# A change to a kernel

A Trainium2 kernel in Tile for eight cores. Each change is traced through the code before it is run; then its result is given, and at the end why.

## The inputs

From the reference program:

~~~python
kernel_name = 'mk_flamingo_gated_d1_seqx_r4_7cdfb2'
~~~

The reference program's inputs, by name, type and shape, before any split over the cores:

~~~text
x: bfloat16 [8, 512, 256]
ctx_512: bfloat16 [8, 512, 128]
g_xattn: bfloat16 [1]
g_ffn: bfloat16 [1]
L0_xattn_Wq: bfloat16 [256, 1024]
L0_xattn_Wk: bfloat16 [128, 1024]
L0_xattn_Wv: bfloat16 [128, 1024]
L0_xattn_Wo: bfloat16 [1024, 256]
L0_xattn_bo: bfloat16 [256]
L0_ffn_gate_w: bfloat16 [8, 256]
L0_ffn_expert_w: bfloat16 [8, 256, 256]
L0_ffn_expert_b: bfloat16 [8, 256]
~~~

## The kernel

This version passes the check below. Lines that stand in the diff are not repeated here, as marked.

~~~python
from contextlib import ExitStack
from concourse import mybir
from concourse.masks import make_identity
F32 = mybir.dt.float32
BF = mybir.dt.bfloat16
ACTF = mybir.ActivationFunctionType
ALU = mybir.AluOpType
ET = mybir.EngineType
NT = 4
# ... lines 10 to 16 stand in the diff
def kernel(tc, ins, outs):
    nc = tc.nc
    out = outs[0]
    with ExitStack() as st:
        cst = st.enter_context(tc.tile_pool(name="cst", bufs=1))
        wk = st.enter_context(tc.tile_pool(name="wk", bufs=2))
        pp = st.enter_context(tc.tile_pool(name="pp", bufs=4))
        psS = st.enter_context(tc.psum_pool(name="psS", bufs=2))
        psM = st.enter_context(tc.psum_pool(name="psM", bufs=4))
        x_sb = cst.tile([128, NT, 256], BF, name="x_sb")
        c_sb = cst.tile([128, NT, 128], BF, name="c_sb")
        wqa = cst.tile([128, 2, 512], BF, name="wqa")
        wqb = cst.tile([128, 2, 512], BF, name="wqb")
        wkk = cst.tile([128, 1024], BF, name="wkk")
        wv = cst.tile([128, 1024], BF, name="wv")
        wo = cst.tile([128, 8, 256], BF, name="wo")
        ew = cst.tile([128, 2, 256], BF, name="ew")
        ewc = cst.tile([128, 2, 256], BF, name="ewc")
        wmine = cst.tile([128, 2, 256], BF, name="wmine")
        WeT = cst.tile([128, 8, 2, 256], BF, name="WeT")
        gw = cst.tile([8, 256], BF, name="gw")
        gwc = cst.tile([8, 256], BF, name="gwc")
        eb = cst.tile([128, 256], BF, name="eb")
        bo = cst.tile([128, 256], BF, name="bo")
        gg = cst.tile([128, 2], BF, name="gg")
# ... lines 42 to 47 stand in the diff
        Q0 = [cst.tile([128, 128], BF, name=f"Q0{p}") for p in range(NP)]
        KT = [cst.tile([128, 512], BF, name=f"KT{p}") for p in range(NP)]
        QT = [cst.tile([128, 384], BF, name=f"QT{p}") for p in range(NP)]
        gT = cst.tile([128, 2, 16], BF, name="gT")
        bot = cst.tile([128, 256], F32, name="bot")
        xb = cst.tile([128, NT, 256], F32, name="xb")
        rall = cst.tile([128, NT, H], F32, name="rall")
        cbbs = [cst.tile([128, 128], BF, name=f"cbb{i}") for i in range(2)]
        every = [cst.tile([128, 8, 256], BF, name=f"every{t}") for t in range(NT)]
        ys = [cst.tile([128, 256], BF, name=f"y{t}") for t in range(NT)]
        On = [cst.tile([128, H, 64], BF, name=f"On{t}") for t in range(NT)]
        ones = cst.tile([128, 1], BF, name="ones")
        okr = cst.tile([128, 2, NT * H], F32, name="okr")
        okb = cst.tile([128, 1], BF, name="okb")
        cnt = cst.tile([1, 32], BF, name="cnt")
        flags = cst.tile([1, 8, 32], BF, name="flags")
# ... lines 64 to 76 stand in the diff
        nc.sync.dma_start(out=wqb[:], in_=wqr[:, :, 512:1024])
        nc.sync.dma_start(out=ew[:], in_=ins["L0_ffn_expert_w"][0].rearrange("(h p) l -> p h l", p=128))
# ... lines 79 to 89 stand in the diff
        for _ in range(30):
            nc.tensor.matmul(warm[:], lhsT=dmy[:], rhs=dmy[:], start=True, stop=True)
        def evac(eng, dst, src):
            if eng == "A":
                nc.scalar.copy(dst, src)
            else:
# ... lines 96 to 203 stand in the diff
            q = Q0[p][rows, :] if nt == 0 else QT[p][rows, (nt - 1) * 128:nt * 128]
            s = psS.tile([128, 512], F32, name="s2", tag="s")
            nc.tensor.matmul(s[:], lhsT=q, rhs=KT[p][rows, :], start=True, stop=True)
            nm = wk.tile([128, 1], F32, name="nm2")
            l = wk.tile([128, 1], F32, name="l2")
            t = pp.tile([128, 512], BF, name="P2", tag="P")
            u = pp.tile([128, NT, 128], BF, name="PT2", tag="P")
            nc.vector.tensor_reduce(nm[:], s[:], mybir.AxisListType.X, ALU.max)
            nc.vector.tensor_scalar(nm[:], nm[:], -0.125, None, ALU.mult)
            nc.scalar.activation(t[:], s[:], ACTF.Exp, bias=nm[:], scale=0.125, accum_out=l[:])
            ps = mtile([128, NT, 128], BF, "ps")
            for m in range(NT):
                nc.tensor.transpose(ps[:, m, :], t[:, m * 128:(m + 1) * 128], ident[:])
            nc.vector.tensor_copy(u[:], ps[:])
            o = mtile([128, 64], F32, "o")
            for m in range(NT):
# ... lines 220 to 449 stand in the diff
            with tc.collective(replica_groups=[list(range(8))], shared_outs=[e[:] for e in every], sems=NT) as c2:
                for nt in range(NT):
# ... lines 452 to 465 stand in the diff
~~~

## The check

Each version is built for the chip and then run in the instruction-level simulator with its race detector on. The run must end, and the outputs must be finite and agree with the reference within bounds. A version can fail by a data race, a semaphore race, a deadlock, NaN or inf, wrong values, a read of memory that it has not written, or a refusal by the build. The simulator fills memory that was never written with NaN and refuses most reads of bytes that still belong to an earlier tile. Tile gives a tile its slot at its first write; tiles of one tag take their slots in the order in which the code first writes them, while other ready work may be reordered; a deadlock over slots is found when the kernel is built.

## Change 1, to the kernel above

~~~diff
--- before.py
+++ after.py
@@ -10,7 +10,33 @@
 H = 16
 NP = 8
 R_MIN, R_MAX = 1e-15, 1e15
-GROUPS = [(0, 2), (2, 4), (4, 6), (6, 8)]
+ACT_EXPERTS = [(7,), (7,), (7,), (4, 5, 6, 7)]
+ORDER = """
+st.3 st.1 ct st.2 ce.A st.0 K.6 ve.1 ve.0 K.1 pw.1 Ke.6.D K.7 Ke.1.A K.5 Ke.7.D pw.0 K.0 Ke.5.A
+V.1.1 xh.1 Ke.0.A K.2 xh.2 xt.1 xh.3 Ve.1.1.A xt.2 xe.1.D Ke.2.D xe.2.A xt.3 K.3 tg xe.3.A K.4 bot
+gc Ke.3.A V.3.1 Q.4.1 Ke.4.A Ve.3.1.D Q.7.1 xb.3 Qe.4.1.A Q.1.1 xh.0 Qe.7.1.A xb.2 cen.0 Q.0.1
+Qe.1.1.A Q.2.1 xb.0 Qe.0.1.A cen.1 Q.5.1 Qe.2.1.A xb.1 Q.6.1 Qe.5.1.D V.0.0 Qe.6.1.A V.2.0 Ve.0.0.D
+V.2.1 Ve.2.0.A wt S.13 Ve.2.1.D V.0.1 E.13 we xt.0 Q.3.1 Ve.0.1.D ws V.1.0 Qe.3.1.A S.8 xe.0.D
+Ve.1.0.D Q.4.0 E.8 Q.6.0 Q.0.0 Qe.4.0.D S.12 Qe.6.0.D Qe.0.0.D Q.5.0 E.12 Q.7.0 Q.1.0 Qe.5.0.D S.4
+Qe.7.0.D Qe.1.0.D Q.2.0 V.3.0 E.4 Qe.2.0.D S.0 Ve.3.0.D Q.3.0 gt E.0 AV.12 Qe.3.0.D S.5 ge AV.13 E.5
+S.1 R.1.2 AV.8 AV.0 E.1 S.2 OT.1.2 AV.4 E.2 OE.1.2.D S.3 AV.1 E.3 AV.5 R.0.0 S.6 AV.2 R.0.2 E.6
+OT.0.0 S.7 OE.0.0.D AV.3 E.7 AV.6 R.0.1 S.9 OT.0.2 E.9 AV.7 OE.0.2.D OT.0.1 S.10 R.0.3 W.0.0
+OE.0.1.A E.10 OT.0.3 W.0.1 OE.0.3.D W.0.2 W.0.3 S.11 X.0 S.14 E.11 AV.9 XS.0 XT.0 AV.10 XE.0.D E.14
+PW.0 S.15 XF.0 LG.0 R.1.0 AV.11 TR.0 E.15 F.0.0 RT.0 F.0.1 R.1.1 RE.0 S.16 CB.0 OT.1.1 E.16 S.19
+OE.1.1.D CC.0 F.0.2 FA.0.0 E.19 FA.0.1 AV.14 AV.15 FA.0.2 CT.0 S.23 CE.0 S.20 FA.0.3 E.23 F.0.3
+R.1.3 OT.1.0 FA.0.4 FB.0.7 OT.1.3 S.21 OE.1.0.D E.20 FA.0.5 W.1.0 OE.1.3.D W.1.1 FA.0.6 W.1.2 E.21
+W.1.3 BI.0 TM.0.7 X.1 S.17 Y.0 S.22 E.17 AV.16 XS.1 SD.0 XT.1 AV.20 AV.21 XE.1.D E.22 PW.1 XF.1
+AV.17 LG.1 S.18 R.2.2 TR.1 F.1.0 E.18 R.2.0 AV.22 RT.1 OT.2.2 AV.23 OE.2.2.A S.29 RE.1 R.2.3 AV.18
+E.29 AV.19 CB.1 OT.2.3 OT.2.0 S.24 OE.2.3.D CC.1 OE.2.0.A FA.1.0 S.27 E.24 W.2.0 R.2.1 F.1.1 FA.1.1
+E.27 OT.2.1 S.28 FA.1.2 F.1.2 OE.2.1.D FA.1.3 E.28 W.2.1 FA.1.4 W.2.2 W.2.3 FA.1.5 CT.1 F.1.3 CE.1
+X.2 BI.1 S.25 FB.1.7 FA.1.6 S.26 XS.2 E.25 TM.1.7 XT.2 AV.28 XE.2.D AV.29 PW.2 Y.1 E.26 LG.2 S.30
+XF.2 SD.1 AV.24 R.3.2 TR.2 AV.25 E.30 AV.26 RT.2 AV.27 S.31 R.3.0 RE.2 F.2.0 E.31 CB.2 AV.30 R.3.1
+OT.3.2 CC.2 OE.3.2.A AV.31 FA.2.0 OT.3.1 OT.3.0 R.3.3 OE.3.1.A OE.3.0.A F.2.1 FA.2.1 GD W.3.0 OT.3.3
+CT.2 FA.2.2 W.3.1 OE.3.3.A W.3.2 CE.2 FA.2.3 GM W.3.3 F.2.3 GE X.3 GS F.2.2 XS.3 FB.2.7 XT.3 XE.3.A
+XF.3 PW.3 LG.3 F.3.2 FA.2.4 TR.3 RT.3 F.3.0 FA.2.5 RE.3 BI.2 TM.2.7 GR F.3.3 F.3.1 CB.3 FA.2.6
+FB.3.4 CC.3 FA.3.0 FB.3.6 CT.3 Y.2 FB.3.7 FA.3.1 FB.3.5 SD.2 CE.3 FA.3.2 BI.3 TM.3.4 TM.3.5 FA.3.3
+TM.3.6 TM.3.7 Y.3 SD.3
+"""
 def input_shard_spec():
     c = ("core_a", "core_b", "hbm")
     return {"x": (c, None, None), "ctx_512": (c, None, None), "L0_ffn_expert_w": (c, None, None)}
@@ -42,6 +68,7 @@
         ident = cst.tile([128, 128], BF, name="ident")
         mhalf = cst.tile([128, 1], F32, name="mhalf")
         V1 = cst.tile([128, NT, H, 66], BF, name="V1")
+        junk = cst.tile([128, 1], F32, name="junk")
         tg = cst.tile([128, 2], F32, name="tg")
         cT = cst.tile([128, 512], BF, name="cT")
         xT = cst.tile([128, 2, 512], BF, name="xT")
@@ -64,13 +91,15 @@
         mn = cst.tile([1, 1], F32, name="mn")
         redo = cst.tile([1, 1], mybir.dt.int32, name="redo")
         main = st.enter_context(ExitStack())
-        main.enter_context(tc.manual_schedule(engines={ET.SP}))
-        nc.gpsimd.memset(eb[:], 0.0)
+        pro = main.enter_context(ExitStack())
+        pro.enter_context(tc.manual_schedule(engines={ET.PE, ET.Activation, ET.DVE, ET.Pool, ET.SP}))
+        nc.gpsimd.memset(mhalf[:], -0.5)
         wqr = ins["L0_xattn_Wq"].rearrange("(k p) f -> p k f", p=128)
         nc.sync.dma_start(out=x_sb[:], in_=ins["x"][0].rearrange("(t p) f -> p t f", p=128))
         nc.scalar.dma_start(out=c_sb[:], in_=ins["ctx_512"][0].rearrange("(p t) f -> p t f", t=NT))
         nc.sync.dma_start(out=wkk[:], in_=ins["L0_xattn_Wk"][:, :])
         nc.scalar.dma_start(out=wqa[:], in_=wqr[:, :, 0:512])
+        nc.scalar.activation(junk[:], mhalf[:], ACTF.Exp)
         nc.sync.dma_start(out=wv[:], in_=ins["L0_xattn_Wv"][:, :])
         nc.sync.dma_start(out=gg[:, 0:1], in_=ins["g_xattn"][:].partition_broadcast(128))
         nc.sync.dma_start(out=gg[:, 1:2], in_=ins["g_ffn"][:].partition_broadcast(128))
@@ -79,11 +108,13 @@
         nc.sync.dma_start(out=gw[:], in_=ins["L0_ffn_gate_w"][:, :])
         nc.sync.dma_start(out=bo[:], in_=ins["L0_xattn_bo"][:].partition_broadcast(128))
         nc.sync.dma_start(out=wo[:], in_=ins["L0_xattn_Wo"].rearrange("(k p) f -> p k f", p=128))
-        nc.sync.dma_start(out=eb[0:8, :], in_=ins["L0_ffn_expert_b"][:, :])
         dmy = cst.tile([128, 128], BF, name="dmy")
         nc.vector.memset(dmy[:], 0.0)
         make_identity(nc, ident[:])
-        nc.gpsimd.memset(mhalf[:], -0.5)
+        nc.gpsimd.memset(eb[:], 0.0)
+        for c in cbbs:
+            nc.gpsimd.memset(c[:], 0.0)
+        nc.sync.dma_start(out=eb[0:8, :], in_=ins["L0_ffn_expert_b"][:, :])
         nc.gpsimd.memset(ones[:], 1.0)
         nc.gpsimd.memset(V1[:, :, :, 64:66], 1.0)
         warm = psS.tile([128, 128], F32, name="warm", tag="s")
@@ -96,108 +127,243 @@
                 nc.vector.tensor_copy(dst, src)
         def mtile(shape, dt, name):
             return psM.tile(shape, dt, name=name, tag="m")
-        def ctxT(eng):
-            ps = mtile([128, 512], BF, "ps")
-            for t in range(NT):
-                nc.tensor.transpose(ps[:, t * 128:(t + 1) * 128], c_sb[:, t, :], ident[:])
-            evac(eng, cT[:], ps[:])
-        lnb = {}
+        def mtile(shape, dt, name):
+            return psM.tile(shape, dt, name=name, tag="m")
+        main.enter_context(tc.manual_schedule(engines={ET.PE, ET.Activation, ET.DVE, ET.Pool, ET.SP}))
+        cc = main.enter_context(tc.collective(replica_groups=[list(range(8))], shared_outs=[e[:] for e in every] + [flags[:], WeT[:]], sems=NT + 2))
+        def send(nt, cc=cc):
+            cc.remote_dma_broadcast_einops(every[nt][:], ys[nt][:], remote_sem=cc.sems[nt], repeat="R p f -> S p R f")
+            cc.wait_inc(cc.sems[nt], 16, acquire=[every[nt][:]])
+            nc.sync.dma_start(out=out[:, nt * 128:(nt + 1) * 128, :].rearrange("r p f -> p r f"), in_=every[nt][:])
         mvs = cst.tile([128, NT, 2], F32, name="mvs")
         ves = cst.tile([128, NT], F32, name="ves")
         rss = cst.tile([128, NT], F32, name="rss")
-        def ln1_stats(t):
-            st6 = cst.tile([128, 6], F32, name=f"st6{t}")
-            nc.vector.bn_stats(st6[:], x_sb[:, t, :])
-            nc.vector.bn_aggr(mvs[:, t, :], st6[:])
-        def ln1_rstd(a, b):
-            nc.vector.tensor_scalar(ves[:, a:b], mvs[:, a:b, 1], 1e-5, None, ALU.add)
-            nc.gpsimd.tensor_tensor(rss[:, a:b], ves[:, a:b], mhalf[:].to_broadcast([128, b - a]), ALU.pow)
-        def ln1_xh(t):
-            xh = cst.tile([128, 256], BF, name=f"xh{t}")
-            nc.vector.tensor_scalar(xh[:], x_sb[:, t, :], mvs[:, t, 0:1], rss[:, t:t + 1], ALU.subtract, ALU.mult)
-            lnb[t] = xh
-        def ln1_xt(t, eng):
-            xh = lnb[t]
-            ps = mtile([128, 2, 128], BF, "ps")
-            for k in range(2):
-                nc.tensor.transpose(ps[:, k, :], xh[:, k * 128:(k + 1) * 128], ident[:])
-            evac(eng, xT[:, :, t * 128:(t + 1) * 128], ps[:])
-        def kproj(p, eng="D"):
-            ps = mtile([128, 512], F32, "ps")
-            nc.tensor.matmul(ps[:], lhsT=wkk[:, p * 128:(p + 1) * 128], rhs=cT[:], start=True, stop=True)
-            evac(eng, KT[p][:], ps[:])
-        def qproj(p, part, eng):
-            lo, hi = (0, 128) if part == 0 else (128, 512)
-            ps = mtile([128, hi - lo], F32, "ps")
-            w = wqa if p < 4 else wqb
-            o = (p % 4) * 128
-            for k in range(2):
-                nc.tensor.matmul(ps[:], lhsT=w[:, k, o:o + 128], rhs=xT[:, k, lo:hi], start=k == 0, stop=k == 1)
-            evac(eng, (Q0 if part == 0 else QT)[p][:], ps[:])
-        def vproj(m, hf, eng):
-            ps = mtile([128, 8, 64], F32, "ps")
-            nc.tensor.matmul(ps[:], lhsT=cT[:, m * 128:(m + 1) * 128], rhs=wv[:, hf * 512:(hf + 1) * 512], start=True, stop=True)
-            evac(eng, V1[:, m, hf * 8:(hf + 1) * 8, 0:64], ps[:])
+        L = {}
+        def evac(eng, dst, src):
+            if eng == "A":
+                nc.scalar.copy(dst, src)
+            else:
+                nc.vector.tensor_copy(dst, src)
         def center(dst, src, n):
             st6 = wk.tile([128, 6], F32, name="cst6")
             mv = wk.tile([128, 2], F32, name="cmv")
             nc.vector.bn_stats(st6[0:n, :], src)
             nc.vector.bn_aggr(mv[0:n, :], st6[0:n, :])
             nc.vector.tensor_scalar(dst, src, mv[0:n, 0:1], None, ALU.subtract)
-        def wet():
-            for oh in range(2):
-                center(ewc[:, oh, :], ew[:, oh, :], 128)
-            ps = mtile([128, 2, 2, 128], BF, "ps")
+        def s_st(t):
+            st6 = cst.tile([128, 6], F32, name=f"st6{t}")
+            nc.vector.bn_stats(st6[:], x_sb[:, t, :])
+            nc.vector.bn_aggr(mvs[:, t, :], st6[:])
+        def s_ve(q):
+            a, b = (0, 1) if q == 0 else (1, NT)
+            nc.vector.tensor_scalar(ves[:, a:b], mvs[:, a:b, 1], 1e-5, None, ALU.add)
+        def s_pw(q):
+            a, b = (0, 1) if q == 0 else (1, NT)
+            nc.gpsimd.tensor_tensor(rss[:, a:b], ves[:, a:b], mhalf[:].to_broadcast([128, b - a]), ALU.pow)
+        def s_xh(t):
+            L["xh", t] = xh = cst.tile([128, 256], BF, name=f"xh{t}")
+            nc.vector.tensor_scalar(xh[:], x_sb[:, t, :], mvs[:, t, 0:1], rss[:, t:t + 1], ALU.subtract, ALU.mult)
+        def s_xt(t):
+            L["xt", t] = ps = mtile([128, 2, 128], BF, "ps")
+            for k in range(2):
+                nc.tensor.transpose(ps[:, k, :], L["xh", t][:, k * 128:(k + 1) * 128], ident[:])
+        def s_xe(t, eng):
+            evac(eng, xT[:, :, t * 128:(t + 1) * 128], L["xt", t][:])
+        def s_ct():
+            L["ct"] = ps = mtile([128, 512], BF, "ps")
+            for t in range(NT):
+                nc.tensor.transpose(ps[:, t * 128:(t + 1) * 128], c_sb[:, t, :], ident[:])
+        def s_ce(eng):
+            evac(eng, cT[:], L["ct"][:])
+        def s_K(p):
+            L["K", p] = ps = mtile([128, 512], F32, "ps")
+            nc.tensor.matmul(ps[:], lhsT=wkk[:, p * 128:(p + 1) * 128], rhs=cT[:], start=True, stop=True)
+        def s_Ke(p, eng):
+            evac(eng, KT[p][:], L["K", p][:])
+        def s_Q(p, part):
+            lo, hi = (0, 128) if part == 0 else (128, 512)
+            L["Q", p, part] = ps = mtile([128, hi - lo], F32, "ps")
+            w = wqa if p < 4 else wqb
+            o = (p % 4) * 128
+            for k in range(2):
+                nc.tensor.matmul(ps[:], lhsT=w[:, k, o:o + 128], rhs=xT[:, k, lo:hi], start=k == 0, stop=k == 1)
+        def s_Qe(p, part, eng):
+            evac(eng, (Q0 if part == 0 else QT)[p][:], L["Q", p, part][:])
+        def s_V(m, hf):
+            L["V", m, hf] = ps = mtile([128, 8, 64], F32, "ps")
+            nc.tensor.matmul(ps[:], lhsT=cT[:, m * 128:(m + 1) * 128], rhs=wv[:, hf * 512:(hf + 1) * 512], start=True, stop=True)
+        def s_Ve(m, hf, eng):
+            evac(eng, V1[:, m, hf * 8:(hf + 1) * 8, 0:64], L["V", m, hf][:])
+        def s_cen(oh):
+            center(ewc[:, oh, :], ew[:, oh, :], 128)
+        def s_wt():
+            L["wt"] = ps = mtile([128, 2, 2, 128], BF, "ps")
             for k in range(2):
                 for oh in range(2):
                     nc.tensor.transpose(ps[:, k, oh, :], ewc[:, oh, k * 128:(k + 1) * 128], ident[:])
-            evac("D", wmine[:], ps[:].rearrange("p k o l -> p k (o l)"))
+        def s_we():
+            nc.vector.tensor_copy(wmine[:], L["wt"][:].rearrange("p k o l -> p k (o l)"))
+        def s_ws():
             cc.remote_dma_broadcast_einops(WeT[:], wmine[:], remote_sem=cc.sems[NT + 1], repeat="R p k f -> S p R k f")
             cc.wait_inc(cc.sems[NT + 1], 16, acquire=[WeT[:]])
-        def gate():
+        def s_gc():
             center(gwc[:], gw[:], 8)
-            ps = mtile([128, 2, 8], BF, "ps")
+        def s_gt():
+            L["gt"] = ps = mtile([128, 2, 8], BF, "ps")
             for k in range(2):
                 nc.tensor.transpose(ps[:, k, :], gwc[:, k * 128:(k + 1) * 128], ident[0:8, 0:8])
-            evac("D", gT[:, :, 0:8], ps[:])
-            nc.vector.tensor_scalar(gT[:, :, 8:16], ps[:], -1.0, None, ALU.mult)
-        def xbias():
+        def s_ge():
+            nc.vector.tensor_copy(gT[:, :, 0:8], L["gt"][:])
+            nc.vector.tensor_scalar(gT[:, :, 8:16], L["gt"][:], -1.0, None, ALU.mult)
+        def s_tg():
+            nc.scalar.activation(tg[:], gg[:], ACTF.Tanh)
+        def s_bot():
             nc.gpsimd.tensor_scalar(bot[:], bo[:], tg[:, 0:1], None, ALU.mult)
-            for t in range(NT):
-                nc.gpsimd.tensor_tensor(xb[:, t, :], x_sb[:, t, :], bot[:], ALU.add)
-        S, P, O = {}, {}, {}
-        def scores(i):
+        def s_xb(t):
+            nc.gpsimd.tensor_tensor(xb[:, t, :], x_sb[:, t, :], bot[:], ALU.add)
+        def s_S(i):
             nt, p = divmod(i, NP)
-            s = psS.tile([128, 2, NT, 128], F32, name="s", tag="s")
+            L["S", i] = s = psS.tile([128, 2, NT, 128], F32, name="s", tag="s")
             q = Q0[p][:, :] if nt == 0 else QT[p][:, (nt - 1) * 128:nt * 128]
             for m in range(NT):
                 for a in range(2):
                     nc.tensor.matmul(s[:, a, m, :], lhsT=KT[p][a * 64:(a + 1) * 64, m * 128:(m + 1) * 128],
                                      rhs=q[a * 64:(a + 1) * 64, :], start=True, stop=True)
-            S[i] = s
-        def expo(i):
-            t = pp.tile([128, 2, NT, 128], BF, name="P", tag="P")
-            nc.scalar.activation(t[:], S.pop(i)[:], ACTF.Exp, scale=0.125)
-            P[i] = t
-        def av(i):
+        def s_E(i):
+            L["P", i] = t = pp.tile([128, 2, NT, 128], BF, name="P", tag="P")
+            nc.scalar.activation(t[:], L["S", i][:], ACTF.Exp, scale=0.125)
+        def s_AV(i):
             nt, p = divmod(i, NP)
-            g = next(k for k, (a, b) in enumerate(GROUPS) if a <= p < b)
-            p0, p1 = GROUPS[g]
-            if p == p0:
-                O[nt, g] = psM.tile([128, 4, 65], F32, name="o", tag="m")
-            o = O[nt, g]
-            t = P.pop(i)
+            if p % 2 == 0:
+                L["O", nt, p // 2] = psM.tile([128, 4, 65], F32, name="o", tag="m")
+            o = L["O", nt, p // 2]
             for a in range(2):
                 h = 2 * p + a
                 for m in range(NT):
-                    nc.tensor.matmul(o[:, h - 2 * p0, :], lhsT=t[:, a, m, :], rhs=V1[:, m, h, 0:65],
+                    nc.tensor.matmul(o[:, h % 4, :], lhsT=L["P", i][:, a, m, :], rhs=V1[:, m, h, 0:65],
                                      start=m == 0, stop=m == NT - 1)
-            if p == p1 - 1:
-                nh = 2 * (p1 - p0)
-                r = rall[:, nt, 2 * p0:2 * p1]
-                nc.vector.reciprocal(r, o[:, 0:nh, 64])
-                nc.vector.tensor_tensor(On[nt][:, 2 * p0:2 * p1, :], o[:, 0:nh, 0:64],
-                                        r.unsqueeze(2).to_broadcast([128, nh, 64]), ALU.mult)
+        def s_R(nt, g):
+            o = L["O", nt, g]
+            r = rall[:, nt, 4 * g:4 * g + 4]
+            nc.vector.reciprocal(r, o[:, :, 64])
+            nc.vector.tensor_tensor(On[nt][:, 4 * g:4 * g + 4, :], o[:, :, 0:64],
+                                    r.unsqueeze(2).to_broadcast([128, 4, 64]), ALU.mult)
+        def s_OT(nt, g):
+            if ("OT", nt) not in L:
+                L["OT", nt] = cst.tile([128, 8, 128], BF, name=f"OT{nt}")
+            L["ot", nt, g] = ps = mtile([128, 2, 128], BF, "ps")
+            for j in range(2):
+                k = 2 * g + j
+                nc.tensor.transpose(ps[:, j, :], On[nt][:, 2 * k:2 * k + 2, :], ident[:])
+        def s_OE(nt, g, eng):
+            evac(eng, L["OT", nt][:, 2 * g:2 * g + 2, :], L["ot", nt, g][:])
+        def s_W(nt, g):
+            if g == 0:
+                L["W", nt] = mtile([128, 256], F32, "wops")
+            for k in (2 * g, 2 * g + 1):
+                nc.tensor.matmul(L["W", nt][:], lhsT=L["OT", nt][:, k, :], rhs=wo[:, k, :], start=k == 0, stop=k == 7)
+        def s_X(nt):
+            L["x1b", nt] = x1b = wk.tile([128, 256], BF, name="x1b")
+            nc.vector.scalar_tensor_tensor(x1b[:], L["W", nt][:], tg[:, 0:1], xb[:, nt, :], ALU.mult, ALU.add)
+        def s_XS(nt):
+            st6 = wk.tile([128, 6], F32, name="st6b")
+            mv = wk.tile([128, 2], F32, name="mvb")
+            L["ve", nt] = ve = wk.tile([128, 1], F32, name="veb")
+            nc.vector.bn_stats(st6[:], L["x1b", nt][:])
+            nc.vector.bn_aggr(mv[:], st6[:])
+            nc.vector.tensor_scalar(ve[:], mv[:, 1:2], 1e-5, None, ALU.add)
+        def s_XF(nt):
+            L["acc", nt] = x1 = wk.tile([128, 256], F32, name="x1")
+            nc.vector.scalar_tensor_tensor(x1[:], L["W", nt][:], tg[:, 0:1], xb[:, nt, :], ALU.mult, ALU.add)
+        def s_PW(nt):
+            L["rstd", nt] = rstd = wk.tile([128, 1], F32, name="rstdb")
+            nc.gpsimd.tensor_tensor(rstd[:], L["ve", nt][:], mhalf[:], ALU.pow)
+        def s_XT(nt):
+            L["xt2", nt] = ps = mtile([128, 2, 128], BF, "ps")
+            for k in range(2):
+                nc.tensor.transpose(ps[:, k, :], L["x1b", nt][:, k * 128:(k + 1) * 128], ident[:])
+        def s_XE(nt, eng):
+            L["x2T", nt] = x2T = wk.tile([128, 2, 128], BF, name="x2T")
+            evac(eng, x2T[:], L["xt2", nt][:])
+        def s_LG(nt):
+            L["lg", nt] = lg = mtile([128, 16], F32, "lg")
+            for k in range(2):
+                nc.tensor.matmul(lg[:], lhsT=L["x2T", nt][:, k, :], rhs=gT[:, k, :], start=k == 0, stop=k == 1)
+        def s_RT(nt):
+            lg, rstd = L["lg", nt], L["rstd", nt]
+            L["lgs", nt] = lgs = wk.tile([128, 8], F32, name="lgs")
+            L["mx", nt] = mx = wk.tile([128, 8], F32, name="mx")
+            L["nm", nt] = nm = wk.tile([128, 1], F32, name="nm")
+            nc.vector.tensor_scalar(lgs[:], lg[:, 0:8], rstd[:], None, ALU.mult)
+            nc.vector.tensor_reduce(nm[:], lg[:, 8:16], mybir.AxisListType.X, ALU.min)
+            nc.vector.max(mx[:], lgs[:])
+            nc.vector.tensor_scalar(nm[:], nm[:], rstd[:], None, ALU.mult)
+        def s_TR(nt):
+            L["tr", nt] = tr = wk.tile([128, 1], F32, name="tr")
+            nc.gpsimd.tensor_tensor(tr[:], tg[:, 1:2], L["rstd", nt][:], ALU.mult)
+        def s_RE(nt):
+            L["ex", nt] = ex = wk.tile([128, 8], F32, name="ex")
+            L["se", nt] = se = wk.tile([128, 1], F32, name="se")
+            nc.scalar.activation(ex[:], L["lgs", nt][:], ACTF.Exp, bias=L["nm", nt][:], accum_out=se[:])
+        def s_CB(nt):
+            L["rs", nt] = rs = wk.tile([128, 1], F32, name="rsr")
+            L["mk", nt] = mk = wk.tile([128, 8], F32, name="mk")
+            L["cb", nt] = cb = wk.tile([128, 8], F32, name="cb")
+            nc.vector.reciprocal(rs[:], L["se", nt][:])
+            nc.vector.scalar_tensor_tensor(mk[:], L["lgs", nt][:], L["mx", nt][:, 1:2], L["ex", nt][:], ALU.is_ge, ALU.mult)
+            nc.vector.tensor_scalar(cb[:], mk[:], rs[:], L["tr", nt][:], ALU.mult, ALU.mult)
+        def s_CC(nt):
+            nc.gpsimd.tensor_scalar(cbbs[nt % 2][:, 0:8], L["mk", nt][:], L["rs", nt][:], tg[:, 1:2], ALU.mult, ALU.mult)
+        def s_CT(nt):
+            L["ct", nt] = ps = mtile([128, 128], BF, "ps")
+            nc.tensor.transpose(ps[:], cbbs[nt % 2][:], ident[:])
+        def s_CE(nt):
+            L["cbT", nt] = cbT = wk.tile([128, 128], BF, name="cbT")
+            nc.vector.tensor_copy(cbT[:], L["ct", nt][:])
+        def s_F(nt, g):
+            if nt == NT - 1 and g >= 2:
+                ps = psS.tile([128, 2, 256], F32, name="sf", tag="s")
+            else:
+                ps = mtile([128, 2, 256], F32, "ps")
+            for k in range(2):
+                nc.tensor.matmul(ps[:], lhsT=L["x2T", nt][:, k, :], rhs=WeT[:, 2 * g:2 * g + 2, k, :], start=k == 0, stop=k == 1)
+            L["f", nt, g] = ps
+        def s_FA(nt, e):
+            nxt = wk.tile([128, 256], F32, name=f"acc{e % 2}")
+            nc.vector.scalar_tensor_tensor(nxt[:], L["f", nt, e // 2][:, e % 2, :], L["cb", nt][:, e:e + 1], L["acc", nt][:],
+                                           ALU.mult, ALU.add)
+            L["acc", nt] = nxt
+        def s_FB(nt, e):
+            L["tmp", nt, e] = tmp = wk.tile([128, 256], BF, name=f"tmp{e}")
+            nc.scalar.activation(tmp[:], L["f", nt, e // 2][:, e % 2, :], ACTF.Copy, scale=L["cb", nt][:, e:e + 1])
+        def s_BI(nt):
+            L["y", nt] = yp = mtile([128, 256], F32, "yp")
+            nc.tensor.matmul(yp[:], lhsT=L["cbT", nt][:], rhs=eb[:], start=True, stop=not ACT_EXPERTS[nt])
+        def s_TM(nt, e):
+            nc.tensor.matmul(L["y", nt][:], lhsT=ident[:], rhs=L["tmp", nt, e][:], start=False, stop=e == ACT_EXPERTS[nt][-1])
+        def s_Y(nt):
+            nc.vector.tensor_tensor(ys[nt][:], L["y", nt][:], L["acc", nt][:], ALU.add)
+        def s_SD(nt):
+            send(nt)
+        def s_GD():
+            r = rall[:].rearrange("p t h -> p (t h)")
+            nc.vector.tensor_scalar(okr[:, 0, :], r, R_MIN, None, ALU.is_ge)
+            nc.vector.scalar_tensor_tensor(okr[:, 1, :], r, R_MAX, okr[:, 0, :], ALU.is_le, ALU.mult)
+            nc.vector.tensor_reduce(okb[:], okr[:, 1, :], mybir.AxisListType.X, ALU.min)
+        def s_GM():
+            L["gm"] = ps = mtile([1, 1], F32, "ps")
+            nc.tensor.matmul(ps[:], lhsT=okb[:], rhs=ones[:], start=True, stop=True)
+        def s_GE():
+            nc.vector.tensor_copy(cnt[:], L["gm"][:].to_broadcast([1, 32]))
+        def s_GS():
+            cc.remote_dma_broadcast_einops(flags[:], cnt[:], remote_sem=cc.sems[NT], repeat="R p f -> S p R f")
+            cc.wait_inc(cc.sems[NT], 16, acquire=[flags[:]])
+        def s_GR():
+            nc.vector.tensor_reduce(mn[:], flags[:], mybir.AxisListType.XY, ALU.min)
+            nc.vector.tensor_scalar(redo[:], mn[:], 127.5, None, ALU.is_lt)
+        steps = {k[2:]: f for k, f in locals().items() if k.startswith("s_")}
+        def step(name, *a):
+            steps[name](*a)
         def safe_head(nt, h):
             p, a = divmod(h, 2)
             rows = slice(a * 64, (a + 1) * 64)
@@ -220,230 +386,9 @@
                 nc.tensor.matmul(o[:], lhsT=u[:, m, :], rhs=V1[:, m, h, 0:64], start=m == 0, stop=m == NT - 1)
             nc.vector.reciprocal(l[:], l[:])
             nc.vector.tensor_scalar(On[nt][:, h, :], o[:], l[:], None, ALU.mult)
-        D = {}
-        def post_ot(nt, g):
-            if g == 0:
-                D[nt, "OT"] = wk.tile([128, 8, 128], BF, name="OT")
-            OT = D[nt, "OT"]
-            ps = mtile([128, 2, 128], BF, "ps")
-            for j in range(2):
-                k = 2 * g + j
-                nc.tensor.transpose(ps[:, j, :], On[nt][:, 2 * k:2 * k + 2, :], ident[:])
-            evac("D", OT[:, 2 * g:2 * g + 2, :], ps[:])
-        def post_wo(nt, k0, k1):
-            OT = D[nt, "OT"]
-            if k0 == 0:
-                D[nt, "wo"] = mtile([128, 256], F32, "wops")
-            ps = D[nt, "wo"]
-            for k in range(k0, k1):
-                nc.tensor.matmul(ps[:], lhsT=OT[:, k, :], rhs=wo[:, k, :], start=k == 0, stop=k == 7)
-        def post_x1(nt):
-            ps = D[nt, "wo"]
-            x1 = wk.tile([128, 256], F32, name="x1")
-            x1b = wk.tile([128, 256], BF, name="x1b")
-            nc.vector.scalar_tensor_tensor(x1b[:], ps[:], tg[:, 0:1], xb[:, nt, :], ALU.mult, ALU.add)
-            st6 = wk.tile([128, 6], F32, name="st6b")
-            mv = wk.tile([128, 2], F32, name="mvb")
-            rstd = wk.tile([128, 1], F32, name="rstdb")
-            ve = wk.tile([128, 1], F32, name="veb")
-            nc.vector.bn_stats(st6[:], x1b[:])
-            nc.vector.bn_aggr(mv[:], st6[:])
-            nc.vector.tensor_scalar(ve[:], mv[:, 1:2], 1e-5, None, ALU.add)
-            nc.gpsimd.tensor_tensor(rstd[:], ve[:], mhalf[:], ALU.pow)
-            nc.vector.scalar_tensor_tensor(x1[:], ps[:], tg[:, 0:1], xb[:, nt, :], ALU.mult, ALU.add)
-            D[nt, "x1"], D[nt, "x1b"], D[nt, "rstd"] = x1, x1b, rstd
-        def post_xt(nt, eng="D"):
-            x1b = D[nt, "x1b"]
-            ps = mtile([128, 2, 128], BF, "ps")
-            for k in range(2):
-                nc.tensor.transpose(ps[:, k, :], x1b[:, k * 128:(k + 1) * 128], ident[:])
-            x2T = wk.tile([128, 2, 128], BF, name="x2T")
-            evac(eng, x2T[:], ps[:])
-            D[nt, "x2T"] = x2T
-        def post_logits(nt):
-            x2T = D[nt, "x2T"]
-            lg = mtile([128, 16], F32, "lg")
-            for k in range(2):
-                nc.tensor.matmul(lg[:], lhsT=x2T[:, k, :], rhs=gT[:, k, :], start=k == 0, stop=k == 1)
-            lgs = wk.tile([128, 8], F32, name="lgs")
-            mx = wk.tile([128, 8], F32, name="mx")
-            nm = wk.tile([128, 1], F32, name="nm")
-            ex = wk.tile([128, 8], F32, name="ex")
-            se = wk.tile([128, 1], F32, name="se")
-            tr = wk.tile([128, 1], F32, name="tr")
-            rstd = D[nt, "rstd"]
-            nc.vector.tensor_scalar(lgs[:], lg[:, 0:8], rstd[:], None, ALU.mult)
-            nc.vector.tensor_reduce(nm[:], lg[:, 8:16], mybir.AxisListType.X, ALU.min)
-            nc.vector.max(mx[:], lgs[:])
-            nc.vector.tensor_scalar(nm[:], nm[:], rstd[:], None, ALU.mult)
-            nc.gpsimd.tensor_tensor(tr[:], tg[:, 1:2], rstd[:], ALU.mult)
-            D[nt, "r"] = lgs, mx, nm, ex, se, tr
-        def post_rexp(nt):
-            lgs, mx, nm, ex, se, tr = D[nt, "r"]
-            nc.scalar.activation(ex[:], lgs[:], ACTF.Exp, bias=nm[:], accum_out=se[:])
-        def post_comb(nt):
-            lgs, mx, nm, ex, se, tr = D[nt, "r"]
-            rs = wk.tile([128, 1], F32, name="rsr")
-            mk = wk.tile([128, 8], F32, name="mk")
-            cb = wk.tile([128, 8], F32, name="cb")
-            nc.vector.reciprocal(rs[:], se[:])
-            nc.vector.scalar_tensor_tensor(mk[:], lgs[:], mx[:, 1:2], ex[:], ALU.is_ge, ALU.mult)
-            nc.vector.tensor_scalar(cb[:], mk[:], rs[:], tr[:], ALU.mult, ALU.mult)
-            nc.gpsimd.tensor_scalar(cbbs[nt % 2][:, 0:8], mk[:], rs[:], tg[:, 1:2], ALU.mult, ALU.mult)
-            D[nt, "cb"] = cb
-            D[nt, "acc"] = D[nt, "x1"]
-        def post_cbt(nt):
-            ps = mtile([128, 128], BF, "ps")
-            nc.tensor.transpose(ps[:], cbbs[nt % 2][:], ident[:])
-            cbT = wk.tile([128, 128], BF, name="cbT")
-            evac("D", cbT[:], ps[:])
-            D[nt, "cbT"] = cbT
-        def post_bias(nt):
-            ps = mtile([128, 256], F32, "ps")
-            nc.tensor.matmul(ps[:], lhsT=D[nt, "cbT"][:], rhs=eb[:], start=True, stop=True)
-            nc.vector.tensor_tensor(ys[nt][:], ps[:], D[nt, "acc"][:], ALU.add)
-        def post_ffn_mm(nt, g):
-            x2T = D[nt, "x2T"]
-            ps = mtile([128, 2, 256], F32, "ps")
-            for k in range(2):
-                nc.tensor.matmul(ps[:], lhsT=x2T[:, k, :], rhs=WeT[:, 2 * g:2 * g + 2, k, :], start=k == 0, stop=k == 1)
-            D[nt, "f", g] = ps
-        def post_ffn_acc(nt, g):
-            ps, cb, acc = D[nt, "f", g], D[nt, "cb"], D[nt, "acc"]
-            for j in range(2):
-                e = 2 * g + j
-                nxt = wk.tile([128, 256], F32, name="acc")
-                nc.vector.scalar_tensor_tensor(nxt[:], ps[:, j, :], cb[:, e:e + 1], acc[:], ALU.mult, ALU.add)
-                acc = nxt
-            D[nt, "acc"] = acc
-        def post_ffn(nt, g):
-            post_ffn_mm(nt, g)
-            post_ffn_acc(nt, g)
-        def tail_ffn_mm(nt, q):
-            x2T = D[nt, "x2T"]
-            ps = psS.tile([128, 4, 256], F32, name="sf", tag="s")
-            for g in (2 * q, 2 * q + 1):
-                for k in range(2):
-                    nc.tensor.matmul(ps[:, 2 * (g % 2):2 * (g % 2) + 2, :], lhsT=x2T[:, k, :], rhs=WeT[:, 2 * g:2 * g + 2, k, :],
-                                     start=k == 0, stop=k == 1)
-            D[nt, "t", q] = ps
-        def tail_combine(nt):
-            cb, acc = D[nt, "cb"], D[nt, "acc"]
-            yp = mtile([128, 256], F32, "yp")
-            for j in range(4):
-                tmp = wk.tile([128, 256], BF, name=f"tmp{j}")
-                nc.scalar.activation(tmp[:], D[nt, "t", 1][:, j, :], ACTF.Copy, scale=cb[:, 4 + j:5 + j])
-                nxt = wk.tile([128, 256], F32, name="acc")
-                nc.vector.scalar_tensor_tensor(nxt[:], D[nt, "t", 0][:, j, :], cb[:, j:j + 1], acc[:], ALU.mult, ALU.add)
-                acc = nxt
-                if j == 0:
-                    post_cbt(nt)
-                nc.tensor.matmul(yp[:], lhsT=ident[:], rhs=tmp[:], start=j == 0, stop=False)
-            nc.tensor.matmul(yp[:], lhsT=D[nt, "cbT"][:], rhs=eb[:], start=False, stop=True)
-            nc.vector.tensor_tensor(ys[nt][:], yp[:], acc[:], ALU.add)
-        cc = main.enter_context(tc.collective(replica_groups=[list(range(8))], shared_outs=[e[:] for e in every] + [flags[:], WeT[:]], sems=NT + 2))
-        def guard_send():
-            r = rall[:].rearrange("p t h -> p (t h)")
-            nc.vector.tensor_scalar(okr[:, 0, :], r, R_MIN, None, ALU.is_ge)
-            nc.vector.scalar_tensor_tensor(okr[:, 1, :], r, R_MAX, okr[:, 0, :], ALU.is_le, ALU.mult)
-            nc.vector.tensor_reduce(okb[:], okr[:, 1, :], mybir.AxisListType.X, ALU.min)
-            ps = mtile([1, 1], F32, "ps")
-            nc.tensor.matmul(ps[:], lhsT=okb[:], rhs=ones[:], start=True, stop=True)
-            nc.vector.tensor_copy(cnt[:], ps[:].to_broadcast([1, 32]))
-            cc.remote_dma_broadcast_einops(flags[:], cnt[:], remote_sem=cc.sems[NT], repeat="R p f -> S p R f")
-            cc.wait_inc(cc.sems[NT], 16, acquire=[flags[:]])
-        def guard_recv():
-            nc.vector.tensor_reduce(mn[:], flags[:], mybir.AxisListType.XY, ALU.min)
-            nc.vector.tensor_scalar(redo[:], mn[:], 127.5, None, ALU.is_lt)
-        def send(nt, cc=cc, sem=0):
-            cc.remote_dma_broadcast_einops(every[nt][:], ys[nt][:], remote_sem=cc.sems[nt], repeat="R p f -> S p R f")
-            cc.wait_inc(cc.sems[nt], 16, acquire=[every[nt][:]])
-            nc.sync.dma_start(out=out[:, nt * 128:(nt + 1) * 128, :].rearrange("r p f -> p r f"), in_=every[nt][:])
-        fa = {i: [] for i in range(24)}
-        fb = {i: [] for i in range(24)}
-        def a_(i, f, *a):
-            fa[i].append((f, a))
-        def b_(i, f, *a):
-            fb[i].append((f, a))
-        a_(0, gate)
-        for p in range(NP):
-            a_(p // 2, qproj, p, 1, "A")
-        b_(1, xbias)
-        for nt in range(NT):
-            j = 4 * nt
-            last = nt == NT - 1
-            for g in range(4):
-                a_(j + g + 1, post_ot, nt, g)
-            a_(j + 3, post_wo, nt, 0, 4)
-            a_(j + 4, post_wo, nt, 4, 8)
-            a_(j + 4, post_x1, nt)
-            b_(j + 4, post_xt, nt, "A" if last else "D")
-            if last:
-                b_(j + 4, guard_send)
-            a_(j + 5, post_logits, nt)
-            a_(j + 5, post_rexp, nt)
-            if last:
-                a_(j + 5, tail_ffn_mm, nt, 0)
-                a_(j + 5, tail_ffn_mm, nt, 1)
-                a_(j + 5, post_comb, nt)
-                a_(j + 5, tail_combine, nt)
-                a_(j + 5, guard_recv)
-                a_(j + 5, send, nt)
-                continue
-            b_(j + 5, post_ffn_mm, nt, 0)
-            a_(j + 6, post_comb, nt)
-            a_(j + 6, post_ffn_acc, nt, 0)
-            a_(j + 6, post_ffn, nt, 1)
-            b_(j + 6, post_cbt, nt)
-            b_(j + 6, post_ffn, nt, 2)
-            a_(j + 7, post_ffn, nt, 3)
-            b_(j + 7, post_bias, nt)
-            b_(j + 7, send, nt)
-        ln1_stats(0)
-        ln1_rstd(0, 1)
-        ctxT("A")
-        kproj(0, "A")
-        ln1_xh(0)
-        ln1_xt(0, "D")
-        qproj(0, 0, "D")
-        scores(0)
-        expo(0)
-        kproj(1, "D")
-        qproj(1, 0, "D")
-        scores(1)
-        expo(1)
-        for t in range(1, NT):
-            ln1_stats(t)
-        ln1_rstd(1, NT)
-        for m in range(NT):
-            vproj(m, 0, "DA"[m % 2])
-        for p in (2, 3):
-            kproj(p, "D")
-            qproj(p, 0, "D")
-        for t in range(1, NT):
-            ln1_xh(t)
-            ln1_xt(t, "DAA"[t - 1])
-        wet()
-        for c in cbbs:
-            nc.gpsimd.memset(c[:], 0.0)
-        nc.scalar.activation(tg[:], gg[:], ACTF.Tanh)
-        for p in (4, 5, 6, 7):
-            kproj(p, "DA"[p % 2])
-            qproj(p, 0, "D")
-        for m in range(NT):
-            vproj(m, 1, "DA"[m % 2])
-        for k in range(18):
-            for i in (2 * k + 2, 2 * k + 3):
-                if i < 32:
-                    scores(i)
-                    expo(i)
-            for f, a in fa[k]:
-                f(*a)
-            for i in (2 * k, 2 * k + 1):
-                if i < 32:
-                    av(i)
-            for f, a in fb[k]:
-                f(*a)
+        for tok in ORDER.split():
+            name, *a = tok.split(".")
+            step(name, *[int(v) if v.isdigit() else v for v in a])
         main.close()
         flag = nc.values_load(redo[:], min_val=0, max_val=1)
         with tc.If(flag > 0):
@@ -452,14 +397,21 @@
                     for h in range(H):
                         safe_head(nt, h)
                     for g in range(4):
-                        post_ot(nt, g)
-                    post_wo(nt, 0, 8)
-                    post_x1(nt)
-                    post_xt(nt)
-                    post_logits(nt)
-                    post_rexp(nt)
-                    tail_ffn_mm(nt, 0)
-                    tail_ffn_mm(nt, 1)
-                    post_comb(nt)
-                    tail_combine(nt)
+                        step("OT", nt, g)
+                        step("OE", nt, g, "D")
+                    for g in range(4):
+                        step("W", nt, g)
+                    for k in ("X", "XS", "XF", "PW", "XT", "XE", "LG", "RT", "TR", "RE", "CB", "CC", "CT", "CE"):
+                        step(k, nt, *(["D"] if k == "XE" else []))
+                    for g in range(4):
+                        step("F", nt, g)
+                    for e in range(8):
+                        if e not in ACT_EXPERTS[nt]:
+                            step("FA", nt, e)
+                        else:
+                            step("FB", nt, e)
+                    step("BI", nt)
+                    for e in ACT_EXPERTS[nt]:
+                        step("TM", nt, e)
+                    step("Y", nt)
                     send(nt, c2)
~~~

### Trace

1. Hunks, in order.
 - Constants: `GROUPS` goes; `ACT_EXPERTS` and the token list `ORDER` come in.
 - `junk` [128,1] is added.
 - The manual schedule now covers PE, Activation, DVE, Pool and SP, where it covered SP only. The `mhalf` memset moves first, and an Exp into `junk` is added.
 - `eb` memset, `cbbs` memsets and the `eb` DMA move.
 - The helper functions become `s_*` steps keyed in `L`; `cc` and `send` move up; tags `acc0`/`acc1`, `tmp{e}` and `OT{nt}` are used.
 - The main loop becomes a walk over `ORDER`; the redo branch calls the same steps.
 - Pools unchanged: `pp` bufs=4 (tag P), `psS` bufs=2 (tag s), `psM` bufs=4 (tag m).

2. Prologue. Does `junk` read unwritten data? `nc.gpsimd.memset(mhalf[:], -0.5)` writes all 128 rows before the Exp, so no. `eb` is still zeroed before its 8-row DMA, and `cbbs` are zeroed before any `CC`. `pro` is entered inside `main` and leaves with `main.close()`; what a nested identical schedule does is not shown, so nothing rests on it.

3. Names. `steps` takes locals beginning with `s_`, so `st` maps to `s_st` and `Ke` to `s_Ke`. `L["ct"]` and `L["ct", nt]` are different keys, as are `("OT", nt)` and `("ot", nt, g)`. No clash.

4. Producers before consumers.
 - `ve.1` follows st.3, st.1 and st.2; `pw.1` precedes `xh.1`.
 - `Q.4.1` follows `xe.3.A`, so xT columns 128 to 511 are written.
 - `Q.4.0` follows `xe.0.D`; `S.13` follows `Qe.5.1.D` and `Ke.5.A`.
 - `AV.12` needs V halves (m,1), all four evacuated by `Ve.0.1.D`; `AV.0` needs (m,0), the last being `Ve.3.0.D`, which precedes it.
 - `LG.0` follows `ge`. Each even AV precedes its odd partner, so `L["O", ...]` exists. Read before write closes.

5. Accumulation. In `s_AV` each head runs m = 0 to 3 back to back in its bank, so another head's `start` comes only after that group is complete. The Trainium skill's PSUM page says `first_mm` clears bits and not data, so finished columns survive. `BI` opens y and `TM` closes it; nt = 3 ends on e = 7, the last TM token. Sound.

6. Tag m, four slots. Do more than four tiles live at once in token order?
 - Early: `K.2`, `V.1.1`, `xt.1` make 3.
 - At `AV.4`: o(1,0), o(0,0), ot(1,2), o(0,2) make 4; `OE.1.2.D` frees one.
 - At `AV.10`: o(1,0), W0, xt2, o(1,1) make 4; `XE.0.D` frees one.
 - At `AV.20`: W1, o(2,0), xt2, o(2,2) make 4.
 - At `F.3.1`: f(2,3), f(3,0), y2, f(3,1) make 4; `FA.2.6` frees one.
 The count never passes 4, so tag m closes.

7. Tag P, four slots, taken by `E.i` on Activation and released after `AV.i` on PE. First trips: E.13, E.8, E.12, E.4 fill all four, and then `E.0 AV.12` follows. Does E.0, a fifth tile, block for ever? On PE, between S.0 and AV.12 stand only `Q.3.0` and `gt`, which need m slots and nothing from E.0. AV.12 therefore runs, P12 is released and E.0 proceeds. This overrun resolves across engines.

8. Tag P, middle. After AV.7 the live set is {9}. E.10 and E.11 make {9,10,11}; AV.9 and AV.10 leave {11}; E.14, AV.11 and E.15 give {14,15}. E.16 and E.19 make {14,15,16,19}, and `AV.14 AV.15` leave {16,19}. E.23 and E.20 make {16,19,23,20}, which is four. The next Activation exponential is `E.21`. The tokens from there are
 `E.21 W.1.3 BI.0 TM.0.7 X.1 S.17 Y.0 S.22 E.17 AV.16`.
 No AV of 16, 19, 20 or 23 stands before `AV.16`. So E.21 must wait for AV.16, the first of them on PE.

9. Can PE reach AV.16? Before it, PE has `W.1.3`, `BI.0`, `TM.0.7`, `S.17` and `S.22`. Tag s has two slots of two banks each. S.23 and S.20 were consumed by E.23 and E.20. S.21 holds one slot, since E.21 has not read it. S.17 takes the other, the one E.20 freed. S.22 is a third tile: it needs the slot of S.21 (read by E.21) or of S.17 (read by E.17, behind E.21 on Activation).

10. The cycle:
 - E.21 waits for a P slot, freed by AV.16 at the earliest.
 - AV.16 stands behind S.22 on PE.
 - S.22 waits for an s slot, freed by E.21, or by E.17 which is behind E.21.
 Could order be relaxed? `manual_schedule(engines={ET.PE, ET.Activation, ...})` holds both engines to the written order, and AV.16 cannot overtake S.22. Could P have more slots? `pp = ... bufs=4` is printed unchanged, and `s_E` takes its tile from `pp` under name "P". Could one of the four tiles have no later reader? AV.19, AV.20 and AV.23 all appear later in `ORDER`, so each tile stays held. In the replaced code `expo(2k+2)` and `expo(2k+3)` were followed by `av(2k)` and `av(2k+1)`, keeping four P tiles at most; that bound left with the loop.

11. Other places, briefly. In tags acc0/acc1, FA.3.2 reuses the slot of FA.2.6 after `Y.2`, so it closes. The x2T, cb and x1b generations two apart are dead by reuse. The redo branch allocates four f tiles after lg and ct are evacuated, and `send(nt, c2)` passes its own collective. Semaphore indices 0 to 5 fit `sems=NT + 2`.

12. Weighing. Data flow, PSUM groups and tag m all close. The P and s slots close a cycle at E.21, S.22 and AV.16 that does not depend on timing. The forecast is that the slot deadlock is met when the kernel is built, before any value is computed.

Verdict before the run: it deadlocks (chance of passing: 6 in 100).

### Result

The version deadlocked.

~~~text
concourse.bass_interp.DeadlockException: Deadlock detected!
Tile P_942 (needed by I-943, InstActivation from kernel.py::234) is waiting for a slot of tag 'P' (without tag= or offset=, a tile's tag is its name) of pool 'pp' (bufs=4); all of that tag's slots are held by P_836, P_854, P_901, P_928.
Tile s_961 (needed by I-962, InstMatmult from kernel.py::230) is waiting for a slot of tag 's' (without tag= or offset=, a tile's tag is its name) of pool 'psS' (bufs=2); all of that tag's slots are held by s_918, s_951.
If the tiles on a line above must be live at the same time, raise bufs= for their tag or give some of them another tag.
Core 0, ins I-963, InstMatmult from kernel.py::230 deadlocked waiting for instruction I-962, InstMatmult from kernel.py::230 to start in instruction I-963
Core 0, ins I-964, InstMatmult from kernel.py::230 deadlocked waiting for instruction I-962, InstMatmult from kernel.py::230 to start in instruction I-964
Core 0, ins I-966, InstMatmult from kernel.py::230 deadlocked waiting for instruction I-963, InstMatmult from kernels/tile_own_7
~~~

## Trying a fix

Steps 8 to 10 found it. P_942 is E.21's tile, behind P_836, P_854, P_901, P_928 of E.16, E.19, E.23, E.20; s_961 is S.22's, behind s_918 and s_951 of S.21 and S.17. `ORDER` needs more P slots than the four that `bufs=4` gives.

~~~diff
--- before.py
+++ after.py
@@ -47,5 +47,5 @@
         cst = st.enter_context(tc.tile_pool(name="cst", bufs=1))
         wk = st.enter_context(tc.tile_pool(name="wk", bufs=2))
-        pp = st.enter_context(tc.tile_pool(name="pp", bufs=4))
+        pp = st.enter_context(tc.tile_pool(name="pp", bufs=6))
         psS = st.enter_context(tc.psum_pool(name="psS", bufs=2))
         psM = st.enter_context(tc.psum_pool(name="psM", bufs=4))
~~~

Counted in token order, P tiles peak at six, at E.17 with 16, 19, 20, 21, 23 and 17 held; the later peak is five, at E.25. Tag s stays within two and tag m within four, so the written order itself can run. Two more slots cost 4 KiB per partition, which the printed tiles leave room for. The remaining risk is a fault behind the deadlock, in the nested schedule or the collective; the weight is on passing. Chance of passing: 87 in 100.

The patched version passed the check.

The pass confirms that six P slots let the written order run, and that no further fault in the nested schedule or the collective stops the check; the patched version was not run on a chip. For the check the patch cures the deadlock: `ORDER` stays whole, no order is added, and 4 KiB per partition is given up. Whether five slots suffice was not run.

## Why change 1 failed

The deciding rule is that Tile gives a slot at the first write, and in straight code (no `If` or loop block) a fixed issue order is safe from a slot deadlock when its live tiles of each tag, counted in that order, never exceed `bufs`. The order comes from `ORDER` with `manual_schedule(engines={ET.PE, ET.Activation, ...})`. Before the change, `manual_schedule(engines={ET.SP})` left PE and Activation to the scheduler, and the loop itself kept to four live P tiles.

On a chip. The build stops while the instructions are being ordered, so no program exists and nothing reaches a chip.

The trace in hindsight. The forecast was right, and by the real cause. Steps 8 to 10 decided it, and they hold: the live set "{16,19,23,20}" recounts to four at E.21, and no AV of those stands before `AV.16`. Step 7's overrun at E.0 resolves through AV.12, and step 6's limit of four for tag m also recounts correctly. The failing run settles that the fixed order is not relaxed to let AV.16 overtake S.22. Step 2 set aside the nested manual schedule, and nothing rested on it; the patched version passes with it in place.

To carry over. When a change fixes the issue order of two engines by hand, count the live tiles of each tag at every allocation. Where a count exceeds `bufs`, check whether the releasing instruction stands behind one that waits on the stalled engine.
